# A change to a kernel

A Trainium2 kernel in raw Bass. Each change is traced through the code before it is run; then its result is given, and at the end why.

## The inputs

The reference program's inputs, by name, type and shape:

~~~text
x: float32 [12500, 64]
src: int32 [400000]
dst: int32 [400000]
edge_attr_64: float32 [400000, 64]
edge_type_8: int32 [400000]
node_type_4: int32 [12500]
L0_gnn_W1: float32 [128, 64]
L0_gnn_b1: float32 [64]
L0_gnn_W2: float32 [64, 64]
L0_gnn_b2: float32 [64]
L1_gnn_u: float32 [128, 64]
L1_gnn_W1: float32 [192, 64]
L1_gnn_b1: float32 [64]
L1_gnn_W2: float32 [64, 64]
L1_gnn_b2: float32 [64]
L2_gnn_W_gc: float32 [64, 3]
L2_gnn_b_gc: float32 [1, 3]
L2_gnn_W_lin: float32 [64, 64]
L2_gnn_b_lin: float32 [64]
L3_gnn_Wk: float32 [4, 64, 64]
L3_gnn_Wq: float32 [4, 64, 64]
L3_gnn_Wv: float32 [4, 64, 64]
L3_gnn_Wa: float32 [4, 64, 64]
L3_gnn_rel_att: float32 [4, 8, 16, 16]
L3_gnn_rel_msg: float32 [4, 8, 16, 16]
L3_gnn_rel_pri: float32 [4, 8]
~~~

## The kernel

This version passes the check below. Parts that the changes do not touch are left out, as marked.

~~~python
from contextlib import ExitStack
import concourse.bass as bass
from concourse import mybir
P = 128
SUB = 5
KS = 5
COLS = SUB * KS
F = 64
NB = 7
H, HD, ET, NTY = 4, 16, 8, 4
HR = HD + 1
ROW3 = H * (HR + 1)
# ... lines 13 to 26 left out
AX = mybir.AxisListType.X
def spread(ap, n):
    return ap.unsqueeze(len(ap.shape)).broadcast_to([*ap.shape, n])
def spread_mid(ap, n):
    return ap.unsqueeze(1).broadcast_to([ap.shape[0], n, ap.shape[1]])
def rows(table, index):
    return bass.IndirectOffsetOnAxis(ap=index, axis=0)
class Link:
    def __init__(self, eng, sem, base):
        self.eng, self.sem, self.base, self.n = eng, sem, base, 0
    def __call__(self, ins):
        ins.then_inc(self.sem, 1)
        self.n += 1
        self.eng.wait_ge(self.sem, self.base + self.n)
def gnn_program(nc, x, src, dst, attr, etype, ntype, w, out):
    N, E = x.shape[0], src.shape[0]
    J = E // P
# ... lines 44 to 47 left out
    NT = -(-N // P)
    NP = NT * P
    NBAT = NT // NB
    LAST = N - (NT - 1) * P
    assert E == P * SUB * CL and T * KS == CL and T % 2 == 1 and NT % NB == 0 and NBAT % 2 == 0 and NBAT >= 4
    NPAIR = T * PER
    assert NPAIR >= CL + NT - 1 and E == CL * NC
    def scratch(name, shape, dt=F32):
        return nc.dram_tensor(name, shape, dt, kind="Internal").ap()
    starts_d = scratch("start_rows", (E, F))
# ... lines 58 to 69 stand in the diff
        return d.rearrange("(t p) f -> p t f", p=P)
    with ExitStack() as ctx, ExitStack() as ctx_a, ExitStack() as ctx_e, ExitStack() as ctx_b, ExitStack() as ctx_p, ExitStack() as ctx_0, ExitStack() as ctx_1, ExitStack() as ctx_2:
        def sb(name, shape, dt=F32, stack=ctx):
            return stack.enter_context(nc.sbuf_tensor(name, shape, dt))
        def sem(name):
            return ctx.enter_context(nc.semaphore(name))
        pair = [ctx.enter_context(nc.psum_tensor(f"pair{i}", [P, 1024], F32)) for i in range(2)]
        bank = [ctx.enter_context(nc.psum_tensor(f"bank{i}", [P, 512], F32)) for i in range(4)]
        x_sb = sb("x_sb", [P, NT + NB, F])
        side = sb("side", [P, NT, F])
# ... lines 80 to 93 left out
        eps_c = sb("eps_c", [P, 1])
        far_c = sb("far_c", [P, 1])
        deg = sb("deg", [P, NT])
        dmask = sb("dmask", [P, NT])
        rdeg = sb("rdeg", [P, NT])
        start_x = sb("start_x", [P, NT], I32)
        end_x = sb("end_x", [P, NT], I32)
# ... lines 101 to 126 left out
        pri = sb("pri", [F, H, ET])
        cnt = sb("cnt", [P, NT])
        lo_of = sb("lo_of", [P, NPAIR])
        pair_i = sb("pair_i", [1, 2, NPAIR], I32)
        A = ctx_a
        s_hb = sb("s_hb", [P, SUB, CL + KS], BF16, A)
        d_hi = sb("d_hi", [P, SUB, CL + KS], U8, A)
        d_lo = sb("d_lo", [P, SUB, CL + KS], U8, A)
        zeros = sb("zeros", [P, COLS * F], F32, A)
        at = [sb(f"at{i}", [P, SUB, KS, KEY], F32, A) for i in range(2)]
        st_sh = [sb(f"st_sh{i}", [P, SUB, KS], BF16, A) for i in range(2)]
        st_dh = [sb(f"st_dh{i}", [P, SUB, KS], BF16, A) for i in range(2)]
# ... lines 139 to 144 stand in the diff
        ends_i = sb("ends_i", [P, NT], I32, A)
        jj = sb("jj", [P, NPAIR], I32, A)
        endT = sb("endT", [NT, 1], F32, A)
        words = side[:].rearrange("p t f -> p (t f)")
# ... lines 149 to 161 left out
        joins_i = sb("joins_i", [1, 2, NC], I32, A)
        joins = sb("joins", [1, 2, NC], F32, A)
        rat = sb("rat", [F, ET, F], F32, A)
        xst = sb("xst", [P, NB, F], F32, A)
        bst = [sb(f"bst{i}", [P, NB, F], F32, A) for i in range(2)]
        xTs = [sb(f"xTs{i}", [F, NB, P], F32, A) for i in range(2)]
        oh_s = [sb(f"oh_s{i}", [P, SUB, NT], BF16, A) for i in range(2)]
        oh_lo = [sb(f"oh_lo{i}", [P, SUB, P], BF16, A) for i in range(2)]
        oh_hi = [sb(f"oh_hi{i}", [P, SUB, NT], BF16, A) for i in range(2)]
# ... lines 171 to 188 left out
        hc = sb("hc", [P, SUB, H * HR])
        sm = sb("sm", [P, 8, NB])
        s4 = sb("s4", [P, 6, NB, H])
# ... lines 192 to 194 left out
        run_sb = [sb(f"run_sb{i}", [P, SUB, KS * ROW3], F32, EDG) for i in range(2)]
# ... lines 196 to 202 left out
        wm = [sb(f"wm{i}", [P, SUB, H, HR], F32, EDG) for i in range(2)]
        ta = sb("ta", [P, SUB, H, HR], F32, EDG)
        EDG.close()
        r1 = sb("r1", [P, NT, ROW3])
        ya = [sb(f"ya{i}", [P, NB, F]) for i in range(3)]
        yb = [sb(f"yb{i}", [P, NB, F]) for i in range(3)]
        sq = sb("sq", [P, NB, F])
        cT = sb("cT", [P, NB, P])
        N0 = ctx_0
        tailT = sb("tailT", [P, 2, NC], F32, N0)
        fullT = sb("fullT", [P, 2, NC], F32, N0)
# ... lines 214 to 219 stand in the diff
        N2 = ctx_2
        xm = [sb(f"xm{i}", [P, NB, NTY, F], F32, N2) for i in range(2)]
        xmT = [sb(f"xmT{i}", [P, NTY // 2, P], F32, N2) for i in range(2)]
        kvT = [sb(f"kvT{i}", [P, P], F32, N2) for i in range(2)]
        trow = [sb(f"trow{i}", [P, ET, 2 * F], F32, N2) for i in range(2)]
        N2.close()
        sel = sb("sel", [P, NB, NTY, F])
        src_in = sem("sources_in")
        ids_in, w_in, x_in, oob_in = sem("ids_in"), sem("w_in"), sem("x_in"), sem("joins_in")
        pre, prep_m, wprep2, prep_x = sem("pre"), sem("prep_m"), sem("wprep2"), sem("parts_done")
        cst_c = sem("cst_c")
        cst_p, cst_v, zeroed, prep, wprep = sem("cst_p"), sem("cst_v"), sem("zeroed"), sem("prep"), sem("wprep")
        e0_z = sem("starts_zeroed")
        l_st, l_tr, l_ev, l_mm, l_a, l_b, l_ao = [sem("l_" + n) for n in
                                                 ("staged", "tr", "ev", "mm", "a", "b", "a_out")]
        l_out = [sem(f"l_b_out{i}") for i in range(2)]
        a_st, a_col, a_cnt, a_sum, a_base, a_init, a_oh, a_od, a_pos, a_prod, a_adv, a_red, a_idx, a_hist, a_pre, a_done = [
            sem("a_" + n) for n in ("staged", "key_column", "counted", "totals", "base", "start", "onehot", "onehot_dst",
                                    "ranks", "prod", "advance", "hist_step", "index", "hist", "prefix", "indices")]
        a_tab, a_end, a_ctm = sem("a_pair_tables"), sem("a_ends"), sem("a_count_sums")
# ... lines 240 to 246 stand in the diff
        c_t1, c_s, c_st = sem("c_keep"), sem("c_run"), sem("c_staged")
        d_q, d_pr, d_ar, d_mp, d_m, d_dm, d_ex, d_wm, d_ta, d_acc, d_st = [
            sem("d_" + n) for n in ("side", "prod", "score", "open", "max", "diff", "exp", "wmsg",
                                    "decay", "acc", "staged")]
        g_in = [sem(f"gat_in{i}") for i in range(KS)]
        e_in = [sem(f"side_in{i}") for i in range(2)]
        r_out = [sem(f"run_out{i}") for i in range(2)]
# ... lines 254 to 259 stand in the diff
        n_out = {c: sem(f"n{c}_out") for c in "12"}
        tp1, tp2, tp4, tq = sem("t_xT"), sem("t_proj"), sem("t_prod"), sem("t_queries")
        ta1, ta2, ta3, tv = sem("t_xT_sb"), sem("t_kvT_sb"), sem("t_rows"), sem("t_masked")
        t_o = [sem(f"t_out{i}") for i in range(2)]
        ch_pre, ch_k = sem("ch_pre"), sem("ch_k")
        ch_n = {c: sem(f"ch_n{c}") for c in "123"}
# ... lines 266 to 272 stand in the diff
        def sides(n, t, tp):
            return 16 * n * tiles_of(tp) + t * 8 + (16 if tp == 0 else 8)
        def gathered(eng, n, t, k):
            eng.wait_ge(g_in[k], (n * T + t) * (16 * SUB) + 16 * SUB)
# ... lines 277 to 285 left out
        def update_done(b):
            return 5 * b + (7 if b < NBAT - 1 else 5)
        def columns_made(b):
            return 3 * b if b else 1
# ... lines 290 to 329 left out
        for h in range(H):
            loads.append((w_rel[F + h * HD:F + (h + 1) * HD, :, h * HD:(h + 1) * HD],
# ... lines 332 to 337 left out
        def _(sp):
            ids = lambda v: v.rearrange("(p s i) -> p s i", p=P, s=SUB)
            sp.dma_start(src_i[:, :, 0:CL], ids(src)).then_inc(src_in, 16)
            sp.dma_start(dst_i[:], ids(dst)).then_inc(ids_in, 16)
            sp.dma_start(t_idx[:, :, 0:CL], ids(etype)).then_inc(ids_in, 16)
            sp.wait_ge(zeroed, ZR)
# ... lines 344 to 349 stand in the diff
                sp.dma_start(nt_i[:, 0:NT - 1], ntype[0:N - LAST].rearrange("(t p) -> p t", p=P)).then_inc(x_in, 16)
                sp.dma_start(nt_i[0:LAST, NT - 1:NT], ntype[N - LAST:N].rearrange("(p a) -> p a", a=1)).then_inc(x_in, 16)
            with nc.allow_non_contiguous_dma("weights"):
                for d, s in loads[len(late):]:
                    sp.dma_start(d, s).then_inc(w_in, 16)
            def load_attr(t, tp, first):
                if not first:
                    scattered(sp, t, tp)
                for s in range(SUB):
                    sp.dma_start(at[tp][:, s, :, 0:F], chains(attr)[:, s, bass.ds(t * (KS * F), KS * F)].rearrange(
# ... lines 360 to 369 left out
            with loop(sp, 0, NBAT - 1, 2) as b0:
                for i in range(2):
# ... lines 372 to 374 left out
                    sp.dma_start(node_tiles(tab_b)[:, bass.ds(b * NB, NB), :], bst[i][:]).then_inc(l_out[i], 16)
            sp.wait_ge(l_a, NBAT + 1)
            sp.dma_start(node_tiles(tab_a), side[:]).then_inc(l_ao, 16)
# ... lines 378 to 381 left out
            def first_out(n):
                sp.wait_ge(fr, 16 * SUB * (n + 1))
                sp.dma_start(chains(starts_d)[:, :, 0:F], first_rows[:]).then_inc(fr_w, 16)
# ... lines 385 to 388 left out
            def load_block(j, i):
                at_block = sp.value_load(pair_i[0:1, 0, bass.ds(j, 1)], min_val=0, max_val=CL - 1)
                sp.dma_start(blk[i][:].unsqueeze(1), blocks_d[:, bass.ds(at_block, 1)]).then_inc(p_ld[i], 16)
            def edge_io(c, side_done, run_done, run_d, width, with_side):
                def load(t, tp):
# ... lines 394 to 400 stand in the diff
                        for i in range(PER):
                            sp.wait_ge(p_mm, t * PER + (i - PER + 1))
                            load_block(t * PER + i, i)
                    if with_side:
# ... lines 405 to 418 left out
                if c == "b":
                    for i in range(PER):
                        sp.wait_ge(p_mm, (T - 1) * PER + (i - PER + 1))
# ... lines 422 to 435 left out
            def table_out(c, b, table):
                sp.wait_ge(n_use[c], b + 1)
# ... lines 438 to 457 left out
            for b in range(NBAT):
                sp.wait_ge(n_use["3"], b + 1)
# ... lines 460 to 465 left out
        def _(pool):
# ... lines 467 to 504 left out
                                            ).then_inc(fr, 16)
            def to_starts(t):
                pool.indirect_dma_start(starts_d, rows(starts_d, start_x[:, t:t + 1]), side[:, t, :], None,
# ... lines 508 to 513 stand in the diff
                to_starts(t)
            for i in range(2):
                pool.wait_ge(l_out[i], 16 + 8 * NBAT)
            def tensor_steps(t, k):
                opened = [i for step in SPREAD[:(k + 2) % KS + 1] for i in step]
                pool.wait_ge(b_msg, t * KS + (k - 3))
                pool.wait_ge(p_mm, t * PER + len(opened) - (PER if k < 3 else 0))
            def gathers(c, table, width, staged, per, used):
                def body(t, tp, first):
                    pool.wait_ge(staged, (t + 1) * per)
                    pool.nop(nofuse=True)
                    for k in range(KS):
# ... lines 526 to 532 left out
                        for s in range(SUB):
                            pool.indirect_dma_start(gat[:, k, s, 0:width], None, table,
                                                    rows(table, gi[tp][:, s, k:k + 1])).then_inc(g_in[k], 16)
                each_iteration(pool, body)
            def node_rows(run_d, width, n):
# ... lines 538 to 543 left out
                for s in range(SUB):
                    pool.indirect_dma_start(run_d, rows(run_d, joined_x[:, s:s + 1]), heads[:, s, 0:width], None,
                                            bounds_check=E - 1, oob_is_err=False).then_inc(k_fix, 16)
# ... lines 547 to 568 left out
        def _(act):
            act.wait_ge(zeroed, ZR)
            def stage_x(b):
                act.activation(xst[:], x_sb[:, bass.ds(b * NB, NB), :], ACT.Copy).then_inc(l_st, 1)
            def products(b, i):
                act.wait_ge(l_tr, b + 1)
                stage_x(b + 1)
                act.activation(xTs[i][:, 0:4, :], pair[0][0:F, 0:512].rearrange("p (c n) -> p c n", c=4),
                               ACT.Copy).then_inc(l_ev, 1)
                act.activation(xTs[i][:, 4:NB, :], pair[0][0:F, 512:512 + (NB - 4) * P]
                               .rearrange("p (c n) -> p c n", n=P), ACT.Copy).then_inc(l_ev, 1)
                act.wait_ge(l_mm, b + 1)
                act.wait_ge(l_out[i], b * 8 + (16 if i == 0 else 8))
                act.activation(bst[i][:], pair[1][:, 0:NB * P].rearrange("p (c n) -> p c n", n=P)[:, :, F:2 * F],
                               ACT.Copy).then_inc(l_b, 1)
            def stage_a(t, tp):
                cs = bass.ds(t * KS, KS)
                act.activation(st_sh[tp][:], s_hb[:, :, cs], ACT.Copy).then_inc(a_st, 1)
                act.activation(st_dh[tp][:], d_hi[:, :, cs], ACT.Copy).then_inc(a_st, 1)
                act.activation(st_dl[tp][:], d_lo[:, :, cs], ACT.Copy).then_inc(a_st, 1)
            def key_column(t, tp):
                act.activation(at[tp][:, :, :, AGW], src_i[:, :, bass.ds(t * KS, KS)], ACT.Copy).then_inc(a_col, 1)
# ... lines 591 to 606 left out
            def stage(c, st, index, t, tp, with_pen):
                cs = bass.ds(t * KS, KS)
                act.activation(gi[tp][:], index[:, :, cs], ACT.Copy).then_inc(st, 1)
                if not with_pen:
                    act.activation(ct[tp][:], cont[:, :, cs], ACT.Copy).then_inc(st, 1)
                else:
                    act.activation(pn[tp][:], cont[:, :, cs], ACT.Copy, bias=-FAR, scale=FAR).then_inc(st, 1)
            act.wait_ge(a_done, 1)
            stage("b", b_st, src_i, 0, 0, True)
            def phase_b(t, tp, first):
                for k in range(KS):
# ... lines 618 to 622 left out
                    act.activation(hT[q][:, 0:2, :], bank[q][:, 0:256].rearrange("p (c n) -> p c n", c=2),
                                   ACT.Relu).then_inc(b_h, 1)
                    act.activation(hT[q][0:F, 2, :], bank[q][0:F, 256:384], ACT.Relu).then_inc(b_h, 1)
# ... lines 626 to 630 left out
            def root(c, n, lane):
                act.wait_ge(n_s[c], n + 1)
                act.activation(sm[:, lane + 2, :], sm[:, lane + 1, :], ACT.Sqrt, bias=eps_c[:, 0:1], scale=1.0 / F
                               ).then_inc(n_rt[c], 1)
            def node_columns(c, m):
                for i, n, source in ((0, 4, 0), (4, NB - 4, 512)):
                    act.activation(cT[0:m, i:i + n, :], pair[0][0:m, source:source + n * P].rearrange(
                        "p (c n) -> p c n", c=n), ACT.Copy).then_inc(n_ev[c], 1)
            def hidden1(b):
                act.wait_ge(n_m["1"], hidden_made(b))
                for i, n, source in ((0, 4, 0), (4, NB - 4, 512)):
                    act.activation(hTn[0:F, i:i + n, :], pair[1][0:F, source:source + n * P].rearrange(
                        "p (c n) -> p c n", c=n), ACT.Relu, bias=c_1[:, 0:1]).then_inc(n_ev["1"], 1)
            def columns1(b):
                act.wait_ge(n_m["1"], columns_made(b))
# ... lines 646 to 669 stand in the diff
                if not first:
                    act.wait_ge(c_s, t * KS)
                stage("c", c_st, src_i, t + 1, 1 - tp, False)
            each_iteration(act, phase_c)
            def columns2(b):
                act.wait_ge(n_m["2"], b * 2 + 1)
                node_columns("2", F)
            def evac_xm(n):
                act.wait_ge(tp1, n + 1)
                act.activation(xmT[n % 2][:], bank[0][:, n % 2 * 256:n % 2 * 256 + 256].rearrange("p (a n) -> p a n", a=2),
                               ACT.Copy).then_inc(ta1, 1)
            def evac_kv(n):
                act.wait_ge(tp2, n + 1)
                act.activation(kvT[n % 2][:], bank[1][:, n % 2 * P:n % 2 * P + P], ACT.Copy).then_inc(ta2, 1)
            def evac_rows(n):
                for hb in range(2):
# ... lines 686 to 688 left out
                    act.activation(trow[n % 2][:, :, hb * F:(hb + 1) * F],
                                   pair[1][:, 512 * hb:512 * hb + 512].rearrange("p (e f) -> p e f", e=ET),
                                   ACT.Copy).then_inc(ta3, 1)
            columns2(0)
            root("2", 0, 4)
# ... lines 694 to 708 left out
            def phase_d(t, tp, first):
                for k in range(KS):
# ... lines 711 to 716 left out
                    act.activation(wm[q][:, :, :, HD], dm[q][:, 1, :, :], ACT.Exp).then_inc(d_ex, 1)
# ... lines 718 to 723 left out
            act.activation(fullT[0:H * HR, :, :], fullT[0:H * HR, :, :], ACT.Exp).then_inc(k_ev, 1)
            act.wait_ge(k_sc, 2)
            act.activation(hw[:, 1:3], hw[:, 1:3], ACT.Exp).then_inc(k_ev, 1)
            def columns3(b):
                act.wait_ge(n_m["3"], b * 2 + 1)
                for i, n in ((0, 4), (4, NB - 4)):
                    act.activation(cT[0:F, i:i + n, :], bank[i // 4][0:F, 0:n * P].rearrange("p (c n) -> p c n", c=n),
                                   ACT.Copy).then_inc(n_ev["3"], 1)
            columns3(0)
            for b in range(NBAT):
                if b + 1 < NBAT:
                    columns3(b + 1)
                root("3", b, 4)
        @block.tensor
        def _(pe):
            def transposes(dst_pair, source, m):
                pe.nop(nofuse=True)
                for i in range(NB):
# ... lines 742 to 748 stand in the diff
                    last = pe.matmul(bank[0][0:F, e * F:(e + 1) * F], rat[:, e, :], rat[:, e, :], start=True, stop=True)
                last.then_inc(prep_m, 1)
                pe.matmul(bank[1][0:F, 0:1], w1u_1[:], u_col[:], start=True, stop=True).then_inc(prep_m, 1)
                pe.wait_ge(wprep, 3)
# ... lines 753 to 770 left out
            hist = bank[2][:, 0:NT]
            pe.matmul(hist, zero_bf[:], zero_bf[:, 0:NT], start=True, stop=False, skip_group_check=True)
            acc = bank[3][:, 0:SUB * NT]
# ... lines 774 to 809 left out
            pe.matmul(bank[1][:, 0:NT], ones[:], deg[:], start=True, stop=True).then_inc(a_hist, 1)
            pe.wait_ge(a_end, 1)
            pe.transpose(bank[2][0:NT, 0:P], ends[:, 3, :], ident[:]).then_inc(a_hist, 1)
# ... lines 813 to 818 left out
            def rows_T(t, tp, k, early):
# ... lines 820 to 828 left out
                pe.transpose(bank[q][0:F, 2 * P:3 * P], ub[q][:, 4, :], ident[:]).then_inc(b_tr, 1)
# ... lines 830 to 841 left out
            def bucket_sums(j, i, early):
                pe.wait_ge(p_oh, j + 1)
                if not early:
                    pe.wait_ge(p_ac, j - 1)
# ... lines 846 to 848 left out
                last.then_inc(p_mm, 1)
# ... lines 850 to 860 left out
            def carry(n, width, parts):
                pe.wait_ge(k_tl, n + 1)
                for j in range(parts):
                    for s in range(SUB):
                        last = pe.transpose(pair[j][0:width, s * P:(s + 1) * P], tails[:, s, j, 0:width], ident[:])
                last.then_inc(k_tr, 1)
                pe.wait_ge(k_fu, n + 1)
                for j in range(parts):
                    into = carT[0:width, j, 0:NC].rearrange("w (p s) -> w s p", s=SUB)
                    for s in range(SUB):
                        last = pe.transpose(bank[j][:, s * width:(s + 1) * width], into[:, s, :],
                                            ident[0:width, 0:width])
                last.then_inc(k_tb, 1)
# ... lines 874 to 879 stand in the diff
                pe.wait_ge(n_ev["1"], columns_done(b))
                for i, n in ((0, 4), (4, NB - 4)):
                    last = pe.matmul(pair[1][0:F, i * P:(i + n) * P], w1_1[:],
                                     cT[:, i:i + n, :].rearrange("p c n -> p (c n)"), start=True, stop=True)
                last.then_inc(n_m["1"], 1)
                if b + 1 < NBAT:
                    columns1(b + 1)
                pe.wait_ge(n_ev["1"], hidden_done(b))
                for i in range(NB):
                    last = pe.matmul(bank[0][:, i * F:(i + 1) * F], hTn[:, i, :], w2_1[:], start=True, stop=True)
                last.then_inc(n_m["1"], 1)
            carry(1, F, 1)
            def columns2(b):
                pe.wait_ge(n_v["2"], b + 1)
                if b:
                    pe.wait_ge(n_ev["2"], 2 * b)
                transposes(pair[0], ya[b % 3], F).then_inc(n_m["2"], 1)
            def products2(b):
                pe.wait_ge(n_ev["2"], 2 * b + 2)
                if b:
                    pe.wait_ge(n_s["2"], b)
                for i in range(NB):
                    last = pe.matmul(bank[2][:, i * (F + 3):(i + 1) * (F + 3)], cT[0:F, i, :], w_2[:],
                                     start=True, stop=True)
                last.then_inc(n_m["2"], 1)
# ... lines 905 to 952 left out
            for b in range(NBAT):
                pe.wait_ge(n_v["3"], b + 1)
# ... lines 955 to 957 left out
                last.then_inc(n_m["3"], 1)
                pe.wait_ge(n_ev["3"], b * 2 + 2)
# ... lines 960 to 965 left out
                last.then_inc(n_m["3"], 1)
        @block.vector
        def _(v):
            TT = v.tensor_tensor
            TS = v.tensor_scalar
# ... lines 971 to 974 left out
            v.memset(zeros[:], 0.0).then_inc(zeroed, 1)
            v.memset(x_sb[:, NT - 1:NT + NB, :], 0.0).then_inc(zeroed, 1)
            v.memset(w_rel[:], 0.0).then_inc(zeroed, 1)
            v.memset(w2_0[:], 0.0).then_inc(zeroed, 1)
            v.memset(src_i[:, :, CL:CL + KS], 0).then_inc(zeroed, 1)
            v.memset(t_idx[:, :, CL:CL + KS], 0).then_inc(zeroed, 1)
            v.memset(cont[:, :, CL:CL + KS], 0.0).then_inc(zeroed, 1)
            v.memset(cont[:, :, 0:1], 0.0).then_inc(zeroed, 1)
            v.memset(nt_i[:], 0).then_inc(zeroed, 1)
# ... lines 984 to 989 left out
            for i in range(2):
                v.memset(at[i][:, :, :, F:F + 1], 1.0).then_inc(pre, 1)
            v.memset(zero_bf[:], 0.0).then_inc(pre, 1)
# ... lines 993 to 999 stand in the diff
            v.tensor_copy(iota_bf[:], iota_i[:]).then_inc(cst_v, 1)
            link(v.tensor_copy(hcol[:], iota_i[:]))
            link(v.tensor_copy(up_bf[:], upper[:]))
            link(TS(lo_bf[:], upper[:], -1.0, 1.0, ALU.mult, ALU.add))
            v.wait_ge(zeroed, ZR)
            v.wait_ge(src_in, 16)
            def part(parts, ids_, *ops):
                link(TS(part_i[:], ids_[:, :, 0:CL], *ops))
# ... lines 1008 to 1013 left out
            for s in range(SUB):
                for c in range(CL // CHUNK):
# ... lines 1016 to 1018 left out
                    TT(of_hi[n % 2][:], spread_mid(iota_bf[:, 0:HIS], CHUNK), spread(d_hi[:, s, cols_], HIS), ALU.is_equal
                       ).then_inc(a_cnt, 1)
                    TT(of_lo[n % 2][:], spread_mid(iota_bf[:, 0:LOS], CHUNK), spread(d_lo[:, s, cols_], LOS), ALU.is_equal
# ... lines 1022 to 1037 left out
            v.tensor_tensor_scan(ends[:, 1, :], ones[:, 0:NT], ends[:, 0, :], 0.0, ALU.mult, ALU.add).then_inc(ch_pre, 1)
# ... lines 1039 to 1060 left out
            def weights():
# ... lines 1062 to 1068 left out
                for ty in range(NTY):
                    TS(nmask[:, ty, 0:NT], nt_i[:], float(ty), None, ALU.is_equal).then_inc(wprep2, 1)
# ... lines 1071 to 1077 left out
                TT(w_rel[0:F, :, 0:F].rearrange("p e (h d) -> p e h d", h=H),
                   bank[0][0:F, :].rearrange("p (e h d) -> p e h d", e=ET, h=H),
                   spread(pri[:].rearrange("p h e -> p e h"), HD), ALU.mult).then_inc(wprep, 1)
                TT(c_1[:], bank[1][0:F, 0:1], b1_1[:], ALU.add).then_inc(wprep2, 1)
                link(v.tensor_copy(fj[:], pair[0][:, 0:NC]))
                TS(fjp[:], fj[:], 1.0, FAR, ALU.subtract, ALU.mult).then_inc(wprep, 1)
# ... lines 1084 to 1104 left out
            def positions(t, tp, k, first):
# ... lines 1106 to 1110 left out
                TT(prod[q][:], bank[3][:, 0:SUB * NT].rearrange("p (s h) -> p s h", s=SUB), oh_s[q][:], ALU.mult
                   ).then_inc(a_prod, 1)
                v.wait_ge(a_prod, n + 1)
                with nc.allow_low_precision(reason="one whole number of each row is not zero"):
                    v.tensor_reduce(ag_idx[tp][:, k, :], prod[q][:], AX, ALU.add).then_inc(a_idx, 1)
# ... lines 1116 to 1126 left out
            v.tensor_copy(deg[:], bank[2][:, 0:NT]).then_inc(a_pre, 1)
            v.wait_ge(a_hist, 2)
            W = lambda i: nwork[:, i, :]
            link(v.tensor_copy(W(0), bank[1][:, 0:NT]))
            v.tensor_tensor_scan(W(1), ones[:, 0:NT], W(0), 0.0, ALU.mult, ALU.add).then_inc(ch_pre, 1)
            link.n += 1
            v.wait_ge(ch_pre, link.n)
# ... lines 1134 to 1144 stand in the diff
            U = lambda i: ends[:, i, :]
            link(TS(U(2), U(1), -(NC - 1) / 2.0, 1.0 / NC, ALU.add, ALU.mult))
            link(v.tensor_copy(ends_i[:], U(2)))
            link(v.tensor_copy(U(2), ends_i[:]))
            link(TS(U(2), U(2), float(CL - 1), None, ALU.min))
            TT(U(3), U(2), hcol[:, 0:NT], ALU.add).then_inc(a_end, 1)
            v.wait_ge(a_hist, 3)
            link(v.tensor_copy(endT[:], bank[2][0:NT, 0:1]))
            TS(past[:], jj[0:NT, :], endT[:, 0:1], None, ALU.is_gt).then_inc(a_end, 1)
            v.wait_ge(a_hist, 4)
            link(TS(lo_of[:], pair[0][:, 0:NPAIR], float(P), None, ALU.mult))
            link(TT(past[0:1, :], jj[0:1, :], pair[0][0:1, 0:NPAIR], ALU.subtract))
            link(TS(pair_i[0:1, 0, :], past[0:1, :], float(CL - 1), None, ALU.min))
            TS(pair_i[0:1, 1, :], pair[0][0:1, 0:NPAIR], float(NT - 1), None, ALU.min).then_inc(a_tab, 1)
# ... lines 1159 to 1164 left out
            link(v.memset(cnt[:], 0.0))
# ... lines 1166 to 1169 left out
            def cols(a, b):
                return a[:, b * NB:(b + 1) * NB]
            def x_rows(b):
                return x_sb[:, b * NB:(b + 1) * NB, :]
# ... lines 1174 to 1183 left out
            def open_max(t, tp, k, first):
                TT(p1[:], previous(tp, k, F, first), spread(pn[tp][:, :, k], F), ALU.add).then_inc(b_p1, 1)
# ... lines 1186 to 1195 left out
            v.memset(side[:], 0.0).then_inc(p_zero, 1)
            v.wait_ge(p_zero, 1)
            def open_bucket(t, i, first):
                j = t * PER + i
                v.wait_ge(p_ld[i], t * 16 + 16)
                if not (first and i < 2):
                    v.wait_ge(p_mm, j - 1)
                v.scalar_tensor_tensor(ohb[i % 2][:], spread_mid(iota_bf[:], SUB), lo_of[:, bass.ds(j, 1)],
                                       spread(blk[i][:, :, AGW], P), ALU.add, ALU.is_equal).then_inc(p_oh, 1)
            def add_bucket(j, i, first):
                tile = v.value_load(pair_i[0:1, 1, bass.ds(j, 1)], min_val=0, max_val=NT - 1)
                v.wait_ge(p_mm, j + 1)
                if not first:
                    v.wait_ge(p_ac, j)
                TT(side[:, bass.ds(tile, 1), :], side[:, bass.ds(tile, 1), :], pair[i % 2][:, 0:F].unsqueeze(1), ALU.add)
                TT(cnt[:, bass.ds(tile, 1)], cnt[:, bass.ds(tile, 1)], pair[i % 2][:, F:AGW], ALU.add).then_inc(p_ac, 1)
# ... lines 1212 to 1241 left out
            v.wait_ge(p_ac, T * PER)
# ... lines 1243 to 1247 left out
            def carry(n, width, parts, run_done):
                v.wait_ge(run_done, NG)
                if parts == 1:
                    v.tensor_copy(tails[:, :, 0, 0:width], run_view(0, width)[:, :, KS - 1, :]).then_inc(k_tl, 1)
                else:
# ... lines 1253 to 1255 left out
                    v.tensor_copy(o[:, :, 1], spread(r[:, :, :, HR], HR)).then_inc(k_tl, 1)
# ... lines 1257 to 1267 left out
                elif n == 1:
                    v.tensor_tensor_scan(upto(0), J0, tT(0), 0.0, ALU.mult, ALU.add).then_inc(k_fu, 1)
                else:
# ... lines 1271 to 1277 left out
                    v.tensor_tensor_scan(upto(0), fT(0), tT(0), 0.0, ALU.mult, ALU.add).then_inc(k_fu, 1)
                v.wait_ge(k_tb, n + 1)
                v.wait_ge(k_in, 16 * SUB * (n + 1))
                if parts == 1:
                    TT(heads[:, :, 0:width], heads[:, :, 0:width],
                       bank[0][:, 0:SUB * width].rearrange("p (s f) -> p s f", s=SUB), ALU.max if n == 0 else ALU.add
                       ).then_inc(k_row, 1)
                else:
                    o = heads[:].rearrange("p s (h d) -> p s h d", h=H)
                    i0, i1 = [bank[j][:, 0:SUB * width].rearrange("p (s h d) -> p s h d", s=SUB, h=H) for j in (0, 1)]
                    kept = hc[:].rearrange("p s (h d) -> p s h d", h=H)
# ... lines 1289 to 1292 left out
                    klink(TT(o[:, :, :, 0:HR], o[:, :, :, 0:HR], spread(hw[:, 1], HR), ALU.mult))
                    klink(TT(kept, i0, spread(hw[:, 2], HR), ALU.mult))
                    TT(o[:, :, :, 0:HR], o[:, :, :, 0:HR], kept, ALU.add).then_inc(k_row, 1)
            def norm(c, link, y, lane, roots, dst):
                mean, var, std, scale = [sm[:, lane + i, :] for i in range(4)]
                link(v.tensor_reduce(mean, y, AX, ALU.add))
                link(TS(mean, mean, -1.0 / F, None, ALU.mult))
                link(TT(y, y, spread(mean, F), ALU.add))
                link(TT(sq[:], y, y, ALU.mult))
                v.tensor_reduce(var, sq[:], AX, ALU.add).then_inc(n_s[c], 1)
                v.wait_ge(n_rt[c], roots)
                link(v.reciprocal(scale, std))
                return TT(dst, y, spread(scale, F), ALU.mult)
# ... lines 1306 to 1344 stand in the diff
                v.wait_ge(c_st, t * 2 + 2)
                v.wait_ge(r_out[tp], sides(1, t, tp))
                for k in range(KS):
                    n = t * KS + k
                    if not (first and k == 0):
                        v.wait_ge(c_s, n)
                    TT(p1[:], previous(tp, k, F, first), spread(ct[tp][:, :, k], F), ALU.mult).then_inc(c_t1, 1)
# ... lines 1352 to 1355 left out
            def gather2(b):
                r = rows_in(b, 1)
                if b >= 3:
                    v.wait_ge(n_m["2"], (b - 3) * 2 + 1)
                TT(ya[b % 3][:], r[:, :, 0:F], spread(cols(dr, b), F), ALU.mult).then_inc(n_v["2"], 1)
            def update2(b):
                z = yb[b % 3][:]
                o = bank[2][:, 0:NB * (F + 3)].rearrange("p (c f) -> p c f", c=NB)
                g = sq[:, :, 0:3]
                v.wait_ge(n_m["2"], b * 2 + 2)
                link2(TT(g, o[:, :, F:F + 3], spread_mid(bgc[:], NB), ALU.add))
                link2(TS(g, g, 0.0, None, ALU.max))
                link2(v.tensor_reduce(sm[:, 0, :], g, AX, ALU.max))
                link2(TT(g, g, spread(sm[:, 0, :], 3), ALU.is_equal))
# ... lines 1370 to 1374 left out
            def typed(b):
                if b >= 2:
                    v.wait_ge(tp1, NB * (b - 1))
                TT(xm[b % 2][:], x_rows(b).unsqueeze(2).broadcast_to([P, NB, NTY, F]),
                   nmask[:, :, b * NB:(b + 1) * NB].rearrange("p y t -> p t y").unsqueeze(3).broadcast_to([P, NB, NTY, F]),
                   ALU.mult).then_inc(tv, 1)
# ... lines 1381 to 1403 left out
            def weigh(t, tp, k):
                n, q = t * KS + k, (tp + k) % 2
                v.wait_ge(d_ex, n * 2 + 2)
                TT(wm[q][:, :, :, 0:HD], gat[:, k, :, F:2 * F].rearrange("p s (h d) -> p s h d", h=H),
                   spread(wm[q][:, :, :, HD], HD), ALU.mult).then_inc(d_wm, 1)
            def decay(t, tp, k, first):
# ... lines 1410 to 1412 left out
                TT(ta[:], before3(tp, k, first)[:, :, :, 0:HR], spread(al[q][:], HR), ALU.mult).then_inc(d_ta, 1)
# ... lines 1414 to 1418 left out
            def phase_d(t, tp, first):
# ... lines 1420 to 1422 left out
                for k in range(KS):
# ... lines 1424 to 1432 left out
                    TT(pr[:], gat[:, k, :, 0:F], cur[:], ALU.mult).then_inc(d_pr, 1)
# ... lines 1434 to 1439 left out
                    v.tensor_reduce(ar[:], pr[:].rearrange("p s (h d) -> p s h d", h=H), AX, ALU.add
# ... lines 1441 to 1443 left out
                    TT(mp[:], before3(tp, k, first)[:, :, :, HR], spread(pn[tp][:, :, k], H), ALU.add
# ... lines 1445 to 1458 left out
            def gather3(b):
                a = rows_in(b, 2).rearrange("p c (h d) -> p c h d", h=H)
                inv = s4[:, b % 3]
                if b >= 3:
# ... lines 1463 to 1469 stand in the diff
                z = yb[b % 3][:]
                v.wait_ge(n_m["3"], b * 2 + 2)
                for c0, n, o in ((0, 4, pair[1]), (4, NB - 4, pair[0])):
                    ins = TT(sel[:, c0:c0 + n], o[:, 0:n * 256].rearrange("p (c a f) -> p c a f", c=n, a=NTY),
                             nmask[:, :, b * NB + c0:b * NB + c0 + n].rearrange("p y t -> p t y").unsqueeze(3)
                             .broadcast_to([P, n, NTY, F]), ALU.mult)
                    if c0 == 0:
                        link3(ins)
                    else:
                        ins.then_inc(tv, 1)
                v.wait_ge(tv, NBAT + b + 1)
                link3(TT(sel[:, :, 0:2], sel[:, :, 0:2], sel[:, :, 2:4], ALU.add))
                link3(TT(z, sel[:, :, 0], x_rows(b), ALU.add))
                link3(TT(z, z, sel[:, :, 1], ALU.add))
# ... lines 1484 to 1490 stand in the diff
            "L3_gnn_Wv", "L3_gnn_Wa", "L3_gnn_rel_msg", "L3_gnn_rel_pri"]
def kernel(**inputs):
    import numpy as _np
    import concourse.bacc as _bacc
# ... lines 1495 to 1509 left out
~~~

## The check

Each version is built for the chip and then run in the instruction-level simulator with its race detector on. The run must end, and the outputs must be finite and agree with the reference within bounds. A version can fail by a data race, a semaphore race, a deadlock, NaN or inf, wrong values, a read of memory that it has not written, or a refusal by the build. The simulator fills memory that was never written with NaN and refuses most reads of bytes that still belong to an earlier tile.

## Change 1, to the kernel above

~~~diff
--- before.py
+++ after.py
@@ -58,12 +58,12 @@
     perm_d = scratch("perm", (E, KEY))
     tab_a = scratch("tab_a", (NP, F))
     tab_b = scratch("tab_b", (NP, F))
-    run0 = scratch("run0", (E, F))
+    run0 = scratch("run0", (E + 1, F))
     tab_x2 = scratch("tab_x2", (NP, F))
-    run2 = scratch("run2", (E, F))
+    run2 = scratch("run2", (E + 1, F))
     tab_q = scratch("tab_q", (NP, F))
     tab_t = scratch("tab_t", (NP * ET, 2 * F))
-    run3 = scratch("run3", (E, ROW3))
+    run3 = scratch("run3", (E + 1, ROW3))
     def chains(d):
         return d.rearrange("(p s i) f -> p s (i f)", p=P, s=SUB)
     def node_tiles(d):
@@ -139,6 +139,7 @@
         st_dl = [sb(f"st_dl{i}", [P, SUB, KS], BF16, A) for i in range(2)]
         ag_idx = [sb(f"ag_idx{i}", [P, KS, SUB], I32, A) for i in range(2)]
         hcol = sb("hcol", [P, P], F32, A)
+        none = sb("none", [1, 2, ROW3], F32, A)
         cntp = sb("cntp", [P, SUB, NT], F32, A)
         base = sb("base", [P, SUB, NT], F32, A)
         ends = sb("ends", [P, 4, NT], F32, A)
@@ -214,6 +215,7 @@
         carT = sb("carT", [P, 2, NC + 1], F32, N0)
         N0.close()
         N1 = ctx_1
+        yz = [sb(f"yz{i}", [P, 2, NB, F], F32, N1) for i in range(2)]
         comb = [sb(f"comb{i}", [P, NB, 2 * F], F32, N1) for i in range(3)]
         hTn = sb("hTn", [F + 1, NB, P], F32, N1)
         N1.close()
@@ -240,7 +242,7 @@
         a_ld = [sem(f"a_ld{i}") for i in range(2)]
         a_sc = [sem(f"a_scat{i}") for i in range(2)]
         p_ld = [sem(f"p_block{i}") for i in range(PER)]
-        p_oh, p_mm, p_ac, p_zero = [sem("p_" + n) for n in ("onehot", "sums", "added", "zeroed")]
+        p_oh, p_mm, p_ac, p_zero, p_mean, p_copy = [sem("p_" + n) for n in ("onehot", "sums", "added", "zeroed", "means", "mean_cols")]
         fr, fr_w, scat = sem("first_rows_in"), sem("first_rows_out"), sem("starts_scattered")
         b_p1, b_a, b_s, b_u, b_tr, b_h, b_msg, b_st = [
             sem("b_" + n) for n in ("open", "side", "run", "sum", "tr", "relu", "msg", "staged")]
@@ -254,6 +256,7 @@
         k_tl, k_tr, k_ev, k_fu, k_tb, k_row, k_in, k_fix, k_sc = [
             sem("k_" + n) for n in ("tails", "tr", "ev", "full", "trback", "rows", "heads_in", "heads_out", "scan")]
         prv = sem("before_in")
+        none_out = sem("edgeless_rows_out")
         n_r = [sem(f"n_rows{b}") for b in range(NBAT)]
         n_use, n_v, n_s, n_rt, n_m, n_ev = [{c: sem(f"n{c}_{n}") for c in "123"} for n in
                                             ("used", "dve", "squares", "root", "pe", "act")]
@@ -266,7 +269,7 @@
         o_out = sem("out_written")
         def run_view(tp, width):
             return run_sb[tp][:, :, 0:KS * width].rearrange("p s (k f) -> p s k f", f=width)
-        ZR = 10
+        ZR = 11
         SPREAD = [[0], [1], [2, 3], [4], [5]]
         def tiles_of(tp):
             return (T + 1 - tp) // 2
@@ -344,6 +347,8 @@
             with nc.allow_non_contiguous_dma("one index of each row of chains"):
                 sp.dma_start(before_i[1:P, 0:1], dst.rearrange("(p i) -> p i", p=P)[0:P - 1, SUB * CL - 1:SUB * CL]
                              ).then_inc(prv, 16)
+            for run_d, which, width in ((run0, 0, F), (run2, 0, F), (run3, 1, ROW3)):
+                sp.dma_start(run_d[E:E + 1, :], none[:, which, 0:width]).then_inc(none_out, 16)
             sp.dma_start(x_sb[:, 0:NT - 1, :], node_tiles(x[0:N - LAST, :])).then_inc(x_in, 16)
             sp.dma_start(x_sb[0:LAST, NT - 1, :], x[N - LAST:N, :]).then_inc(x_in, 16)
             with nc.allow_non_contiguous_dma("small index rows"):
@@ -394,7 +399,7 @@
                     sp.dma_start(edge0[tp][:].rearrange("p s k f -> p s (k f)"),
                                  chains(starts_d)[:, :, bass.ds(t * (KS * F), KS * F)]).then_inc(e_in[tp], 16)
                 def store(t, tp):
-                    sp.dma_start(chains(run_d)[:, :, bass.ds(t * (KS * width), KS * width)],
+                    sp.dma_start(chains(run_d[0:E, :])[:, :, bass.ds(t * (KS * width), KS * width)],
                                  run_view(tp, width).rearrange("p s k f -> p s (k f)")).then_inc(r_out[tp], 16)
                 def body(t, tp):
                     if c == "b":
@@ -508,6 +513,7 @@
                                         bounds_check=E - 1, oob_is_err=False).then_inc(scat, 16)
             pool.wait_ge(l_ao, 16)
             pool.wait_ge(a_done, 1)
+            pool.wait_ge(none_out, 48)
             pool.wait_ge(e0_z, 16 * T)
             first_of_chains(tab_a, l_ao, 16)
             for t in range(NT):
@@ -646,24 +652,42 @@
                 node_columns("1", P)
             def update1(b):
                 act.wait_ge(n_m["1"], update_made(b))
+                if b >= 2:
+                    act.wait_ge(n_use["1"], b - 1)
+                act.activation(yz[b % 2][:, 1], bank[0][:, 0:NB * F].rearrange("p (c f) -> p c f", c=NB), ACT.Relu
+                               ).then_inc(n_ev["1"], 1)
+            def roots1(i, low, high):
+                act.wait_ge(n_s["1"], i + 1)
+                act.activation(sm[:, 4 + low:4 + high, :], sm[:, 2 + low:2 + high, :], ACT.Sqrt, bias=eps_c[:, 0:1],
+                               scale=1.0 / F).then_inc(n_rt["1"], 1)
+            def mean_columns(b):
                 if b >= 3:
-                    act.wait_ge(n_use["1"], b - 2)
-                act.activation(yb[b % 3][:], bank[0][:, 0:NB * F].rearrange("p (c f) -> p c f", c=NB), ACT.Relu
-                               ).then_inc(n_ev["1"], 1)
-            root("1", 0, 0)
+                    act.wait_ge(n_m["1"], columns_made(b - 3))
+                act.activation(comb[b % 3][:, :, F:2 * F], side[:, b * NB:(b + 1) * NB, :], ACT.Copy).then_inc(p_copy, 1)
+            act.wait_ge(p_mean, 1)
+            for b in range(3):
+                mean_columns(b)
+            roots1(0, 0, 1)
             columns1(0)
             hidden1(0)
-            root("1", 1, 0)
+            roots1(1, 0, 1)
             columns1(1)
-            for b in range(NBAT):
-                if b + 2 < NBAT:
-                    root("1", 2 + 2 * b, 0)
+            for b in range(NBAT - 3):
                 update1(b)
-                root("1", 3 + 2 * b if b + 2 < NBAT else NBAT + b, 4)
-                if b + 1 < NBAT:
-                    hidden1(b + 1)
-                if b + 2 < NBAT:
-                    columns1(b + 2)
+                roots1(b + 2, 0, 2)
+                hidden1(b + 1)
+                columns1(b + 2)
+                mean_columns(b + 3)
+            roots1(NBAT - 1, 0, 1)
+            update1(NBAT - 3)
+            hidden1(NBAT - 2)
+            columns1(NBAT - 1)
+            roots1(NBAT, 1, 2)
+            update1(NBAT - 2)
+            hidden1(NBAT - 1)
+            roots1(NBAT + 1, 1, 2)
+            update1(NBAT - 1)
+            roots1(NBAT + 2, 1, 2)
             act.wait_ge(n_use["1"], NBAT)
             stage("c", c_st, src_i, 0, 0, False)
             def phase_c(t, tp, first):
@@ -742,7 +766,7 @@
                     last = pe.transpose(dst_pair[0:m, i * P:(i + 1) * P], source[:, i, 0:m], ident[:])
                 return last
             pe.wait_ge(cst_v, 3)
-            pe.wait_ge(pre, 5)
+            pe.wait_ge(pre, 6)
             def weights():
                 pe.wait_ge(wprep, 2)
                 for e in range(ET):
@@ -874,6 +898,7 @@
             carry(0, F, 1)
             def columns1(b):
                 pe.wait_ge(n_v["1"], b + 1)
+                pe.wait_ge(p_copy, b + 1)
                 transposes(pair[0], comb[b % 3], 2 * F).then_inc(n_m["1"], 1)
             columns1(0)
             for b in range(NBAT):
@@ -993,7 +1018,9 @@
             v.memset(eps_c[:], LN_EPS).then_inc(pre, 1)
             v.memset(nmask[:, :, NT:NT + 1], 0.0).then_inc(pre, 1)
             v.memset(before_i[:, 0:1], -1).then_inc(zeroed, 1)
-            v.wait_ge(pre, 5)
+            v.memset(none[:], 0.0).then_inc(pre, 1)
+            v.wait_ge(pre, 6)
+            v.memset(none[:, 1].rearrange("a (h d) -> a h d", h=H)[:, :, HD], 1.0).then_inc(zeroed, 1)
             link = Link(v, ch_pre, 0)
             v.wait_ge(cst_p, 7)
             v.tensor_copy(idn_bf[:], ident[:]).then_inc(cst_v, 1)
@@ -1134,11 +1161,12 @@
             link(TT(W(1), W(1), W(0), ALU.subtract))
             link(TT(W(1), W(1), bank[0][:, 0:NT], ALU.add))
             link(TT(W(2), W(1), deg[:], ALU.add))
-            link(TS(W(2), W(2), -1.0, 0.0, ALU.add, ALU.max))
-            link(v.tensor_copy(end_x[:, 0:NT], W(2)))
             link(TS(W(3), deg[:], 0.0, SKIP, ALU.is_equal, ALU.mult))
             link(TT(start_x[:], W(1), W(3), ALU.add))
             link(TS(dmask[:], deg[:], 1.0, None, ALU.min))
+            link(TS(W(2), W(2), -1.0 - E, None, ALU.add))
+            link(TT(W(2), W(2), dmask[:], ALU.mult))
+            link(TS(end_x[:, 0:NT], W(2), float(E), None, ALU.add))
             link(TS(W(4), deg[:], 1.0, None, ALU.max))
             link(v.reciprocal(rdeg[:], W(4)))
             link(TT(dr[:], rdeg[:], dmask[:], ALU.mult))
@@ -1306,39 +1334,67 @@
             def rows_in(b, n):
                 v.wait_ge(n_r[b], 16 * NB * (n + 1))
                 return r1[:, b * NB:(b + 1) * NB, :]
-            def stages(first, second):
-                first(0)
-                first(1)
-                for b in range(NBAT):
-                    if b + 2 < NBAT:
-                        first(b + 2)
-                    second(b)
             link1, link2, link3 = [Link(v, ch_n[c], 0) for c in "123"]
             roots = {c: 0 for c in "123"}
             def root_of(c):
                 roots[c] += 1
                 return roots[c]
-            def gather1(b):
-                y, both = ya[b % 3][:], comb[b % 3]
+            def open1(b, slot):
                 r = rows_in(b, 0)
-                link1(TT(y, r[:, :, 0:F], spread(cols(dmask, b), F), ALU.mult))
-                link1(TT(y, y, x_rows(b), ALU.add))
+                return TT(yz[slot][:, 0], r[:, :, 0:F], x_rows(b), ALU.add)
+            def close1(b):
+                z = yz[b % 2][:, 1]
+                v.wait_ge(n_ev["1"], update_done(b))
+                return TT(z, z, comb[b % 3][:, :, 0:F], ALU.add)
+            def norms1(i, slot, low, high):
+                y = yz[slot][:, low:high]
+                s2 = sel[:].rearrange("p c a f -> p (c a f)")[:, 0:2 * NB * F].rearrange(
+                    "p (a c f) -> p a c f", a=2, c=NB)[:, low:high]
+                mean, var, std, scale = [sm[:, 2 * n + low:2 * n + high, :] for n in range(4)]
+                link1(v.tensor_reduce(mean, y, AX, ALU.add))
+                link1(TS(mean, mean, -1.0 / F, None, ALU.mult))
+                link1(TT(y, y, spread(mean, F), ALU.add))
+                link1(TT(s2, y, y, ALU.mult))
+                v.tensor_reduce(var, s2, AX, ALU.add).then_inc(n_s["1"], 1)
+                v.wait_ge(n_rt["1"], i + 1)
+                link1(v.reciprocal(scale, std))
+            def input1(b, slot):
                 if b >= 3:
                     v.wait_ge(n_m["1"], columns_made(b - 3))
-                link1(norm("1", link1, y, 0, root_of("1"), both[:, :, 0:F]))
-                TT(both[:, :, F:2 * F], side[:, b * NB:(b + 1) * NB, :], spread(cols(cnt, b), F), ALU.mult
-                   ).then_inc(n_v["1"], 1)
-            def update1(b):
-                y = yb[b % 3][:]
-                v.wait_ge(n_ev["1"], update_done(b))
-                link1(TT(y, y, comb[b % 3][:, :, 0:F], ALU.add))
-                norm("1", link1, y, 4, root_of("1"), x_rows(b)).then_inc(n_use["1"], 1)
+                TT(comb[b % 3][:, :, 0:F], yz[slot][:, 0], spread(sm[:, 6, :], F), ALU.mult).then_inc(n_v["1"], 1)
+            def output1(b):
+                TT(x_rows(b), yz[b % 2][:, 1], spread(sm[:, 7, :], F), ALU.mult).then_inc(n_use["1"], 1)
+            def first1(b, i, slot):
+                link1(open1(b, slot))
+                norms1(i, slot, 0, 1)
+                input1(b, slot)
+                v.wait_ge(n_v["1"], b + 1)
+            def both1(b):
+                link1(open1(b + 2, b % 2))
+                link1(close1(b))
+                norms1(b + 2, b % 2, 0, 2)
+                input1(b + 2, b % 2)
+                output1(b)
+                v.wait_ge(n_v["1"], b + 3)
+                v.wait_ge(n_use["1"], b + 1)
+            def second1(b, i):
+                link1(close1(b))
+                norms1(i, b % 2, 1, 2)
+                output1(b)
                 v.wait_ge(n_use["1"], b + 1)
             klink(TS(cnt[:], cnt[:], 1.0, None, ALU.max))
             klink(v.reciprocal(cnt[:], cnt[:]))
             carry(0, F, 1, b_s)
-            link1(v.memset(hTn[F:F + 1, :, :], 1.0))
-            stages(gather1, update1)
+            link1(TT(side[:], side[:], spread(cnt[:], F), ALU.mult))
+            v.memset(hTn[F:F + 1, :, :], 1.0).then_inc(p_mean, 1)
+            v.wait_ge(p_mean, 1)
+            first1(0, 0, 0)
+            first1(1, 1, 1)
+            for b in range(NBAT - 3):
+                both1(b)
+            first1(NBAT - 1, NBAT - 1, (NBAT - 3) % 2)
+            for b in range(NBAT - 3, NBAT):
+                second1(b, b + 3)
             v.wait_ge(n_out["1"], 16 * NBAT)
             link1(TT(x_sb[:, 0:NT, :], x_sb[:, 0:NT, :], spread_mid(blin[:], NT), ALU.add))
             def phase_c(t, tp, first):
@@ -1463,7 +1519,6 @@
                     v.wait_ge(n_v["3"], b - 2)
                     v.wait_ge(n_m["3"], (b - 3) * 2 + 1)
                 link3(v.reciprocal(inv, a[:, :, :, HD]))
-                link3(TT(inv, inv, spread(cols(dmask, b), H), ALU.mult))
                 TT(ya[b % 3][:].rearrange("p c (h d) -> p c h d", h=H), a[:, :, :, 0:HD], spread(inv, HD), ALU.mult
                    ).then_inc(n_v["3"], 1)
             def update3(b):
@@ -1484,7 +1539,11 @@
                 norm("3", link3, z, 4, root_of("3"), x_rows(b)).then_inc(n_use["3"], 1)
                 v.wait_ge(n_use["3"], b + 1)
             carry(2, H * HR, 2, d_acc)
-            stages(gather3, update3)
+            gather3(0)
+            for b in range(NBAT):
+                if b + 1 < NBAT:
+                    gather3(b + 1)
+                update3(b)
 _INS = ["x", "src", "dst", "edge_attr_64", "edge_type_8", "node_type_4"]
 _WEIGHTS = ["L0_gnn_W1", "L0_gnn_b1", "L0_gnn_W2", "L0_gnn_b2", "L1_gnn_u", "L1_gnn_W1", "L1_gnn_b1",
             "L1_gnn_W2", "L1_gnn_b2", "L2_gnn_W_gc", "L2_gnn_b_gc", "L2_gnn_b_lin", "L3_gnn_Wk", "L3_gnn_Wq",
~~~

### Trace

1. Hunks, in order.
- `run0`, `run2`, `run3` gain row E.
- New tile `none` [1,2,72] in stack A.
- New `yz[0..1]` [P,2,7,64], first in stack N1.
- New semaphores `p_mean`, `p_copy`, `none_out`; `ZR` goes from 10 to 11.
- SP writes row E of three tables; `store` slices `[0:E]`; Pool waits `none_out` 48.
- ACT's layer 1 is rewritten: relu goes into `yz`, plus `roots1` and `mean_columns`.
- PE waits `pre` 6 and `p_copy`.
- DVE clears `none`; `end_x` becomes E for nodes without edges.
- DVE's layer 1 is rewritten, with `sel` as scratch for squares; `side` is scaled once.
- Layer 3 drops a `dmask` factor and gathers one batch ahead.

2. Row E and `none`: is it written before SP reads it? `v.memset(none[:], 0.0)` counts on `pre`: two `at` columns, `zero_bf`, `eps_c`, `nmask`, `none`, which is 6. DVE waits for 6 before the strided memset of 1.0, which raises `zeroed`. SP reads after `sp.wait_ge(zeroed, ZR)`, and one `zeroed` increment was added against ZR 10 to 11. ROW3 is 4 × 18 = 72, so `(h d)` has d = 18 and index HD = 16 holds the 1.0. Three DMAs give `none_out` 48, which Pool awaits in full. Each full DMA count is 16, and the wait is for the sum of all of them, so the source is dead when Pool passes.

3. `end_x`: with deg > 0, W(2) is end − 1 − E, times 1, plus E, giving end − 1. With deg = 0 it is E. The gather in `node_rows` that uses this index lies among lines left out, so its bounds check cannot be read. For run3 an edgeless row gives numerator 0 and denominator 1, so dropping the `dmask` factor in `gather3` leaves 0. For run0 the row is 0, which replaces the `dmask` product in `open1`.

4. ACT counts on `n_ev["1"]`: does `update_done(b)` = 5b + 7 still match? columns 0 gives 2, hidden 0 gives 4, columns 1 gives 6, update 0 gives 7. Then hidden 1 (9), columns 2 (11), update 1 (12), as 5 + 7. At the tail, update NBAT−3 stands at 5·NBAT − 8; hidden, columns and update make 5·NBAT − 3, equal to 5(NBAT−2) + 7. Hidden and update then make 5·NBAT, equal to 5(NBAT−1) + 5. The counts agree.

5. Could DVE and ACT wait on each other? DVE `first1(0,0,0)` raises `n_s` to 1; ACT `roots1(0,0,1)` answers with `n_rt` 1. The same happens for 1. `both1(0)` needs `n_ev` 7, which ACT reaches after `roots1(1,..)`, `columns1(1)` and `update1(0)`. Then `n_s` 3 meets `roots1(2,0,2)`. At the tail, `first1(NBAT-1, NBAT-1, ..)` meets `roots1(NBAT - 1, 0, 1)`, and `second1` uses roots NBAT to NBAT+2, matched in order. `mean_columns(b+3)` waits for `columns_made(b)`, long passed by then. PE's `p_copy` wait is met: three copies come after `p_mean` = 1, and later ones run ahead. No cycle.

6. `sm` lanes: mean 0:2, var 2:4, std 4:6, scale 6:8 in [P,8,7]. ACT reads 2+low and writes 4+low. `input1` reads lane 6 and `output1` lane 7. These fit.

7. Where does `sel` lie? The allocation lines read: `carT` in N0, `N0.close()`, `N1 = ctx_1`, `yz`, `comb`, `hTn`, `N1.close()`, `N2 = ctx_2`, four pairs of tiles, `N2.close()`, then `sel = sb("sel", [P, NB, NTY, F])`. Each close gives the bytes back, so N0, N1, N2 and `sel` start at the same address. Before the change `sel` was used only in `update3`, after the N1 and N2 tiles were dead. Now `norms1` uses it while N1 is live.

8. Bytes. `yz[0]` holds 2 × 7 × 64 × 4 = 3584 bytes per partition, at the base of N1. `sel` holds 7 × 4 × 64 × 4 = 7168 bytes from that base. `s2` is the first 2 × 7 × 64 = 896 floats of `sel`, 3584 bytes. So `s2` covers exactly `yz[0]`, with the same (a c f) layout.

9. First trip, `first1(0, 0, 0)`. `open1` writes `yz[0][:, 0]`, bytes 0 to 1791. `norms1(0, 0, 0, 1)` sets low 0 and high 1, so `y` is bytes 0 to 1791 and `s2` is bytes 0 to 1791. The line `link1(TT(s2, y, y, ALU.mult))` writes the squares over the centred values, under the name `sel`. The variance is read from `sel`, and that is still correct. Then `input1` executes `TT(comb[b % 3][:, :, 0:F], yz[slot][:, 0], ...)`: it reads `yz[0]`, whose bytes were last written as `sel`. No write through `yz` lies between. This read is of another tile's data and would be refused; were it let through, the input would be (x−mean)²·scale.

10. Is it instead a race first? `s2` and `y` are both DVE operands, and every step is linked through `link1` with a wait; `n_rt` follows `n_s`. Middle trip `both1(1)`: `y` is `yz[1]`, and `s2` overwrites both halves of `yz[0]`. ACT's next write there is `update1(2)`, which follows `roots1(3,..)` on ACT, and that waits for `n_s` 4, after `s2` has been read. The overlap is ordered, so no race is needed. Even trips repeat step 9 for both halves; the last, `second1(NBAT-1)`, uses `yz[1]` since NBAT is even.

11. Does another tile intervene to move `sel`? The printed allocation between `N0.close()` and `sel` has no omitted lines, and `sb` defaults to `ctx`, whose top is back at that base after N2 closes. Only an allocator that never reuses closed space would separate them, and then the closes would serve nothing.

12. Remaining places. `comb` is written by ACT only after `p_mean`, which follows `carry(0)`, so the N0 tiles are dead. The `side` scaling precedes `p_mean`. Layer 3's new order still has `gather3(b)` ahead of `update3(b)`, with the b ≥ 3 waits met earlier.

13. Weighing: the overlap of `sel` with `yz[0]` strikes the first batch on every schedule. The first event it produces is the read of `yz[0]` in `input1` on bytes belonging to `sel`; wrong values would come next if that read were allowed. The forecast is a refused read.

Verdict before the run: it reads memory that it has not written, or goes out of bounds (chance of passing: 6 in 100).

### Result

The version read memory that it had not written, or went out of bounds.

~~~text
RuntimeError: Attempt to read data for sbuf tensor yz0 (id: 165) accessed memory that's potentially conflicting with
  - sel (line 73, 
~~~

## Trying a fix

Steps 8 and 9 found this: `yz0` (id 165) is the tile being read, in `input1`, and `sel`, where the message is cut, holds its bytes through `s2`. The squares need bytes disjoint from live N1 tiles; a separate tile inside N1 supplies them and leaves `sel` to `update3`.

~~~diff
--- before.py
+++ after.py
@@ -219,4 +219,5 @@
         comb = [sb(f"comb{i}", [P, NB, 2 * F], F32, N1) for i in range(3)]
         hTn = sb("hTn", [F + 1, NB, P], F32, N1)
+        sqz = sb("sqz", [P, 2, NB, F], F32, N1)
         N1.close()
         N2 = ctx_2
@@ -1349,6 +1350,5 @@
             def norms1(i, slot, low, high):
                 y = yz[slot][:, low:high]
-                s2 = sel[:].rearrange("p c a f -> p (c a f)")[:, 0:2 * NB * F].rearrange(
-                    "p (a c f) -> p a c f", a=2, c=NB)[:, low:high]
+                s2 = sqz[:, low:high]
                 mean, var, std, scale = [sm[:, 2 * n + low:2 * n + high, :] for n in range(4)]
                 link1(v.tensor_reduce(mean, y, AX, ALU.add))
~~~

`sqz` lies behind `hTn`, so no other N1 tile shares its bytes, and only DVE touches it, ordered by `link1`, `n_s` and `n_rt`. N1 grows from 21504 to 25088 bytes per partition, below N2's 25600, so the peak stays. What remains is a fault hidden behind the refused read, above all the unseen bounds of the gather through `end_x`, or the new order of layer 3; the counts traced for layer 1 speak for a pass. Chance of passing: 85 in 100.

The patched version passed the check.

The run confirms that squares held in `sqz` clear the refused read, and that no further fault stood behind it in the check; the patched version was not run on a chip. The patch cures the fault and adds no ordering. It gives up only the reuse of `sel` as scratch. Allocating `sel` before `N1 = ctx_1` would also keep the bytes apart (not run), but it would raise the top of N2 by 7168 bytes per partition. Row E and layer 3 were not tested alone.

## Why change 1 failed

The deciding rule comes from the check: most reads of bytes that now belong to another tile are refused, even where every access is in order. Before the change the squares of layer 1 went to `sq`, which is allocated before N1 and shares none of its bytes, and the printed uses of `sel` came in `update3`, after N1 was dead. A chip would be harmed too: by the code, `comb` would receive squared deviations times the scale for the batches held in `yz[0]` (not run).

The trace in hindsight. The forecast was right, by the real cause. Steps 7 to 9 decided it. The recounts hold: 896 floats, `n_ev` of 5·NBAT − 3 and 5·NBAT at the tail, `pre` 6, `none_out` 48. Step 11 relied on a closed stack's space being reused; the message naming the two tiles against each other settles that. Step 3 left the bounds check in `node_rows` open because its line is left out; the first result does not settle it, though the patched version passes with row E and the new `end_x`.

To carry over. When a change borrows an existing tile as scratch in another phase, compare its address range with every tile that is live in that phase. Here the borrowed part of a tile allocated after the closes lay exactly on `yz[0]`.
